# A change to a kernel

A Trainium2 kernel in raw Bass. Each change is traced through the code before it is run; then its result is given, and at the end why.

## The inputs

From the reference program:

~~~python
kernel_name = 'mk_vit_tower_d1_tok_img256_r4_731083'
~~~

The reference program's inputs, by name, type and shape:

~~~text
x: float32 [64, 1, 224, 224]
L0_tok_weight: float32 [1600, 64]
L0_tok_bias: float32 [64]
L0_attn_w_qkv: float32 [192, 64]
L0_attn_b_qkv: float32 [192]
L0_attn_w_proj: float32 [64, 64]
L0_attn_b_proj: float32 [64]
L0_attn_scale: float32 []
L0_attn_riem_scale: float32 []
L0_attn_grassman_scale: float32 []
L0_attn_bn_gamma: float32 [24]
L0_attn_bn_beta: float32 [24]
L0_attn_bn_mean: float32 [24]
L0_attn_bn_var: float32 [24]
L0_attn_conv_w: float32 [8, 24]
L0_attn_conv_b: float32 [8]
L0_ffn_router_w1: float32 [64, 32]
L0_ffn_router_b1: float32 [32]
L0_ffn_router_w2: float32 [32, 6]
L0_ffn_router_b2: float32 [6]
L0_ffn_expert_w1: float32 [6, 64, 64]
L0_ffn_expert_b1: float32 [6, 64]
L0_ffn_expert_w2: float32 [6, 64, 64]
L0_ffn_expert_b2: float32 [6, 64]
L0_ffn_expert_w3: float32 [6, 64, 64]
L0_ffn_expert_b3: float32 [6, 64]
~~~

## The kernel

This version passes the check below. Parts that the changes do not touch are left out, as marked.

~~~python
from contextlib import ExitStack
import concourse.bass as bass
from concourse import mybir
B, IMG = 64, 224
PH, PW, SH, SW = 64, 25, 64, 12
NH = (IMG - PH) // SH + 1
NW = (IMG - PW) // SW + 1
N = NH * NW
C, H = 64, 8
D = C // H
E, RH = 6, 32
EPS = 1e-5
PAIRS = B // 2
COLS = PAIRS * N
GROUPS = 4
GP = PAIRS // GROUPS
GN = GP * N
NC4 = 4
NI = 8
QB = (N + NI - 1) // NI
HI = H * NI
QM = (QB + 1) * NI
XW = SW * (NW - 1) + PW
SP = GP // 2
SN = SP * N
STEPS = 2 * GROUPS
STRIPS = SP * NH
# ... lines 28 to 37 left out
TOK = WO * C
TT = 2 * N
VW = H * 4 * D
BESIDE = 10
LATE, LATE_AT = 9, 11
T2 = PAIRS // 2
BP = PAIRS // 2
BT = T2 // 2
# ... lines 46 to 52 stand in the diff
                    ("ident", 128), ("eye64", 64), ("center", 128), ("avg", 128), ("headmask", H), ("eye8", D * D),
                    ("wq", 128), ("wk", 128), ("wv_a", C), ("wv_b", C),
                    ("conv", 3 * HI), ("wproj", 128), ("wr1", 2 * RH), ("wr2", 2 * E), ("b3", 128), ("erow", EW),
                    ("w1", 3 * 128), ("w2", 3 * 128), ("w3", 3 * C)]:
        where[name] = (at, at + n)
        at += n
    return where, at
# ... lines 60 to 64 left out
def vit_tower_kernel(nc, x, wpack, out):
# ... lines 66 to 71 left out
    with ExitStack() as ctx:
        def sb(name, shape, dtype=f32):
            return ctx.enter_context(nc.sbuf_tensor(name, shape, dtype))
        PS = ctx.enter_context(nc.psum_tensor("banks", [128, 8 * 512], f32))
        bank = [PS[:, 512 * i:512 * (i + 1)] for i in range(8)]
        def bank_pair(i, rows, n):
            return PS[0:rows, 512 * i:512 * (i + 2)].rearrange("p (r c) -> p r c", r=2)[:, :, 0:n]
        W = sb("weights", [128, NCOLS - TOK])
        taps = sb("taps", [128, 2 * TOK])
        def w(name, rows=128):
            a, b = COL[name]
            return W[0:rows, a - TOK:b - TOK]
        def tap(u, r):
            a = (0 if u % 2 == r else TOK) + (u // 2) * C
            return taps[64 * r:64 * r + 64, a:a + C]
        def vec(name, rows=128, n=1):
            a = COL["vec"][0] - TOK + VEC[name]
            return W[0:rows, a:a + n]
        ident = w("ident")
        h_sb = sb("h", [128, COLS])
        q_sb = sb("q", [128, COLS + 8])
        k_sb = sb("k", [128, COLS])
        n_sb = sb("normed", [128, COLS])
        KBD = sb("kbd", [128, PAIRS * 2 * N])
        VBD = sb("vbd", [128, PAIRS * VW])
        xc = sb("centered", [128, 2 * GN])
        sq = sb("square", [128, 2 * GN])
        var_eps = sb("var_eps", [TT, 2 * GROUPS * 8])
        rstd = sb("rstd", [TT, 2 * GROUPS * 8])
        minus_half = sb("minus_half", [128, 8])
        tokens_qk = sb("tokens_qk", [64, 2 * 4 * 128])
        grams_0 = sb("grams_0", [128, 8 * C + D * 32])
        atop = sb("first_tokens", [128, D * 32])
        convw = sb("convw", [2 * HI, 3 * HI])
        mixc = sb("mixc", [2 * HI, 16])
        qbd = [sb(f"qbd{u}", [128, QB * HI]) for u in range(2)]
        stash = sb("values_late", [128, LATE * 2 * N])
        ones = sb("ones", [128, 3 * 2 * D])
        perm = sb("perm", [128, 128])
        wproj = sb("wproj_heads", [128, 128])
        bproj = sb("bproj_values", [128, 1])
        pr = [sb(f"probs{u}", [128, NC4 * 128]) for u in range(2)]
        pixels_sb = [sb("pixels0", [128, RAWS * XG]), sb("pixels1", [128, ROWS * BG])]
# ... lines 115 to 126 stand in the diff
            return pixels_sb[0][:, (e % RAWS) * XG:(e % RAWS + 1) * XG]
        def phases(g):
            return pixels_sb[1][:, (g % ROWS) * BG:(g % ROWS + 1) * BG].rearrange("p (u s k c) -> p u s k c", u=SW, s=2, k=2)
        at = [0]
        def part(b, n):
            a = at[0]
            at[0] += n
            assert at[0] <= (RAWS * XG, ROWS * BG)[b], at[0]
            return pixels_sb[b][:, a:a + n]
        qk_tok = [tokens_qk[0:N, u * 512:(u + 1) * 512] for u in range(2)]
        gmask = [grams_0[:, u * 4 * C:(u + 1) * 4 * C] for u in range(2)]
        cgram = grams_0[:, 8 * C:8 * C + D * 32]
        aug = part(0, 4 * D * 3 * D)
        etmp = part(0, 4 * D * 2 * D)
        small = part(0, 256)
        linv = part(0, 4 * D * D)
        ik = part(0, 2 * D * D)
        iqk = part(0, 4 * D * D)
        zcols = part(0, D * BP)
        prods = part(0, D // 2 * 4 * D * D)
        mmat = part(0, 4 * D * D)
        bdm = part(0, BP * 128)
        at[0] = 0
        h1 = [hidden[:, u * 2 * GN:(u + 1) * 2 * GN] for u in range(2)]
        h2 = [part(0, 3 * GN) for _ in range(4)]
        osb = part(0, T2 * 2 * C)
        at[0] = 0
        er = [part(1, 3 * 2 * NC4 * N) for _ in range(2)]
        tb = [part(1, 2 * NC4 * N) for _ in range(2)]
        pts = [part(1, H * QM) for _ in range(2)]
        rmax = [part(1, 8) for _ in range(2)]
        rmaxc = [part(1, 8) for _ in range(2)]
# ... lines 159 to 165 stand in the diff
        outt = [part(1, GN) for _ in range(2)]
        S = {n: ctx.enter_context(nc.semaphore(n)) for n in """
            w_embed w_rest w_late pix0 pix1 pix2 pix3 pix4 pix5 pix6 pix7 taps_done sort_v sort_a raw_pads embed gelu_done prep prep_pow
            half_s xc_done sq_done cen_mm var_mm eps_s pow_s bc_mm xn_done
            zero_vbd zero_bdm pads
            q_mm k_mm q_done k_done kbd_k tok_tr v_mm qk_tok_done v_tok_done
            gram_mm gmask_done cgram_done atop_cp atop_mm g_mm aug_done elim pivots table qr_pow lu linv_done sel_mm
            mstep z_mm ik_cp sel_cp z_cp bd_done kp_mm kp_done cvec_mm cvec
# ... lines 174 to 188 stand in the diff
            return buf[:, (g % 2) * GN:(g % 2 + 1) * GN]
        def to_phases(eng, copy, e, lo, hi, done):
            g, k = divmod(e, 2)
            eng.wait_ge(S[f"pix{e}"], 16 * 6)
            eng.wait_ge(S["raw_pads"], 1)
            if g >= ROWS:
                eng.wait_ge(S["embed"], g - ROWS + 1)
            src = raw(e).rearrange("p (s c u) -> p u s c", s=2, u=SW)
            copy(phases(g)[:, lo:hi, :, k, :], src[:, lo:hi]).then_inc(S[done], 1)
        def norm_parts(buf, g, tag=""):
            a = (GROUPS * (tag == "2") + g) * 8
            return buf[:, a:a + 8]
        @block.sync
        def _(sp):
            early = COL["wproj"][0]
            sp.dma_start(taps[:, 0:TOK], wpack[:, 0:TOK]).then_inc(S["w_embed"], 16)
            for e in range(STEPS):
                if e >= RAWS:
                    sp.wait_ge(S["sort_v"], e - RAWS + 1)
                    sp.wait_ge(S["sort_a"], e - RAWS + 1)
                dst = raw(e).rearrange("p (a c) -> p a c", a=STRIPS)
                for s in range(2):
                    b0 = s * PAIRS + e * SP
                    src = x[b0:b0 + SP, 0, 0:2 * SH, 0:XW].rearrange("b r c -> r b c")
                    sp.dma_start(dst[:, HS * s:HS * s + SP, 0:XW], src).then_inc(S[f"pix{e}"], 16)
                    for r in range(2):
                        src = x[b0 + 2 * r:b0 + 2 * r + 2, 0, 2 * SH:3 * SH, 0:XW].rearrange("b r c -> r b c")
                        sp.dma_start(dst[64 * r:64 * r + 64, HS * s + SP:HS * s + HS, 0:XW], src).then_inc(S[f"pix{e}"], 16)
# ... lines 217 to 239 stand in the diff
                    r0 = half * COLS + g * GN
                    sp.dma_start(outf[r0:r0 + GN, :].rearrange("(t p) c -> p t c", p=TT),
                                 tiles[:, half]).then_inc(S["stored"], 16)
            sp.wait_ge(S["stored"], 16 * 2 * GROUPS)
        @block.gpsimd
        def _(pool):
            pool.memset(pixels_sb[0][:, :].rearrange("p (a c) -> p a c", c=PER * SW)[:, :, XW:], 0.0).then_inc(S["raw_pads"], 1)
            pool.memset(minus_half[:, :], -0.5).then_inc(S["half_s"], 1)
            pool.memset(VBD[:, :], 0.0).then_inc(S["zero_vbd"], 1)
# ... lines 249 to 262 left out
            def inverse_std(g, tag=""):
                pool.wait_ge(S[f"eps{tag}_s"], g + 1)
                pool.tensor_tensor(norm_parts(rstd, g, tag), norm_parts(var_eps, g, tag), minus_half[0:TT, 0:8],
# ... lines 266 to 281 left out
            def block_queries(s, u, wait):
# ... lines 283 to 287 left out
                pool.tensor_tensor(qbd[u][:, :].rearrange("p (c h i) -> p c h i", c=QB, h=H),
                                   qv.unsqueeze(2).to_broadcast([128, QB, H, NI]),
                                   w("headmask").unsqueeze(1).unsqueeze(3).to_broadcast([128, QB, H, NI]),
                                   ALU.mult).then_inc(S["qbd_ready"], 1)
            def second_products():
# ... lines 293 to 298 left out
                for j in range(J):
                    pool.tensor_tensor(prods[:, j * 256:(j + 1) * 256].rearrange("p (h c a) -> p h c a", h=4, c=D),
                                       iqv[:, :, j, :].unsqueeze(3).to_broadcast([128, 4, D, D]),
                                       ikv[:, :, j, :].unsqueeze(2).to_broadcast([128, 4, D, D]),
                                       ALU.mult).then_inc(S["mstep"], 1)
# ... lines 304 to 310 left out
            def second_blocks():
# ... lines 312 to 315 left out
                for g in range(2):
                    for half in range(2):
                        r = slice(64 * half, 64 * half + 64)
                        dst = bdm[r, g * GP * 128:(g + 1) * GP * 128].rearrange("p (a c) -> p a c", c=128)
                        pool.tensor_tensor(dst[:, :, 64 * half:64 * half + 64].rearrange("p a (h c) -> p a h c", c=D),
                                           z[r, g * GP:(g + 1) * GP, :].unsqueeze(2).to_broadcast([64, GP, H, D]),
                                           w("headmask")[r].unsqueeze(1).unsqueeze(3).to_broadcast([64, GP, H, D]),
                                           ALU.mult).then_inc(S["bd_done"], 1)
# ... lines 324 to 335 left out
            inverse_std(3)
            first_eight(1)
            pool.wait_ge(S["atop_cp"], 4)
            keys(1)
            pool.wait_ge(S["kbd_k"], GROUPS)
            pool.wait_ge(S["w_rest"], 16)
# ... lines 342 to 357 stand in the diff
                    second_products()
                elif s == 14:
                    second_blocks()
                    pool.wait_ge(S["bd_done"], 8)
                elif s == 25:
                    inverse_std(0, "2")
# ... lines 364 to 370 left out
        def _(act):
            def squares_ln(g):
# ... lines 373 to 375 left out
                nc.scalar.activation(slot(sq, g), bank[2][:, 0:GN], ACT.Square).then_inc(S["sq_done"], 1)
            def squares_ln2(g):
# ... lines 378 to 380 left out
                nc.scalar.activation(slot(sq, g), slot(xc, g), ACT.Square).then_inc(S["sq2_done"], 1)
            def center(g):
                if g >= 2:
                    act.wait_ge(S["xn_done"], g - 1)
                nc.scalar.activation(slot(xc, g), bank[2][:, 0:GN], ACT.Copy).then_inc(S["xc_done"], 1)
# ... lines 386 to 390 left out
            def act_copy(dst, src):
                return nc.scalar.activation(dst, src, ACT.Copy)
            def sort(e):
                to_phases(act, act_copy, e, DVE_PHASES[e], SW, "sort_a")
            def gelu(g):
                act.wait_ge(S["w_rest"], 16)
                act.wait_ge(S["embed"], g + 1)
                for r in range(2):
                    src = bank[r][:, 0:2 * EN].rearrange("p (e a j) -> p e a j", e=2, j=NW)
                    dst = h_sb[:, gcols(g)].rearrange("p (e a i j) -> p e a i j", e=2, a=SP, i=NH)
# ... lines 401 to 412 left out
            def value_tokens(g):
                act.wait_ge(S["zero_vbd"], 1)
                act.wait_ge(S["v_mm"], g + 1)
                for half in range(2):
                    r = slice(64 * half, 64 * half + N)
                    nc.scalar.activation(vbd[r, g * GP:(g + 1) * GP, :, half, 0:D],
                                         bank[6][r, :].rearrange("p (a h d) -> p a h d", a=GP, d=D),
                                         ACT.Copy).then_inc(S["v_tok_done"], 1)
            def qk_tokens(t):
# ... lines 422 to 424 left out
                nc.scalar.activation(qk_tok[t % 2], bank[4 + t % 2][0:N, :], ACT.Copy).then_inc(S["qk_tok_done"], 1)
            def grass_keys(b):
                for g in (2 * b, 2 * b + 1):
                    act.wait_ge(S["kp_mm"], g + 1)
                    nc.scalar.activation(kbd[:, g * GP:(g + 1) * GP, 1, :],
                                         bank[KEY_BANKS[b][g % 2]][:, 0:GN].rearrange("p (a n) -> p a n", n=N),
                                         ACT.Copy).then_inc(S["kp_done"], 1)
# ... lines 432 to 434 left out
            nc.scalar.activation(taps[0:64, TOK:2 * TOK], taps[64:128, 0:TOK], ACT.Copy).then_inc(S["taps_done"], 1)
# ... lines 436 to 479 left out
            def squares(s, u, wait):
# ... lines 481 to 486 left out
                nc.scalar.activation(e, src.rearrange("p g (c k n) -> p g c k n", k=2, n=N)[:, :, :, 0, :],
                                     ACT.Copy).then_inc(S["sq3"], 1)
                nc.scalar.activation(r, src, ACT.Square).then_inc(S["sq3"], 1)
            def exponentials(s, u, wait):
# ... lines 491 to 493 left out
                dst = pr[u][:, :].rearrange("p (c g n) -> p (c g) n", g=2, n=64)[:, :, 0:N]
                nc.scalar.activation(dst, tb[u].rearrange("p (a n) -> p a n", n=N),
                                     ACT.Exp).then_inc(S["exp_s"], 1)
            def keys_out(s, u, wait):
                act.wait_ge(S["tr_s"], s + 1)
                if wait:
                    act.wait_ge(S["av_s"], s - 1)
                nc.scalar.activation(pts[u][0:64 + N, :].rearrange("p (h x i) -> p x h i", h=H, i=NI)[:, 0:QB],
                                     bank[4][0:64 + N, 0:QB * HI].rearrange("p (x h i) -> p x h i", x=QB, h=H),
                                     ACT.Copy).then_inc(S["pt_s"], 1)
            def values_out(s):
                act.wait_ge(S["av_s"], s + 1)
                nc.scalar.activation(stash[:, s * 2 * N:(s + 1) * 2 * N].rearrange("p (k n) -> p k n", k=2),
                                     bank[5][:, 0:128].rearrange("p (k n) -> p k n", k=2)[:, :, 0:N], ACT.Copy).then_inc(S["stash_s"], 1)
            def step(s, u, steady=False):
# ... lines 509 to 512 left out
                if steady or s < PAIRS:
                    squares(s, u, steady or s >= 2)
                if 3 <= s < LATE + 3:
                    values_out(s - 3)
            def swap_halves():
                act.wait_ge(S["w_late"], 16)
                b2 = W[:, COL["vec"][0] - TOK + VEC["b2_0"]:COL["vec"][0] - TOK + VEC["b2_0"] + 3]
                for half in range(2):
                    r, other = slice(64 * half, 64 * half + 64), slice(64 * (1 - half), 64 * (1 - half) + 64)
                    nc.scalar.activation(w3s[r, :], w("w3")[other, :], ACT.Copy).then_inc(S["swapped"], 1)
                    nc.scalar.activation(b2s[r, :], b2[other, :], ACT.Copy).then_inc(S["swapped"], 1)
                act.wait_ge(S["swapped"], 4)
            def projection_weights():
                act.wait_ge(S["wproj_mm"], 1)
                nc.scalar.activation(wproj[:, :], bank[6][:, 0:128], ACT.Copy).then_inc(S["wproj_done"], 1)
                nc.scalar.activation(bproj[:, :], bank[6][:, 128:129], ACT.Identity, bias=vec("bproj")).then_inc(S["wproj_done"], 1)
            def router_hidden(b):
                for g in (2 * b, 2 * b + 1):
                    act.wait_ge(S["rh_mm"], g + 1)
                    nc.scalar.activation(slot(rh, g)[0:2 * RH], bank[6 + g % 2][0:2 * RH, 0:GN], ACT.Relu,
                                         bias=vec("br1", 2 * RH)).then_inc(S["rh_done"], 1)
            def router_logits(b):
                for g in (2 * b, 2 * b + 1):
# ... lines 536 to 538 left out
                    nc.scalar.activation(slot(lg, g)[0:2 * E], bank[6 + g % 2][0:2 * E, 0:GN], ACT.Identity,
                                         bias=vec("br2", 2 * E)).then_inc(S["lg_done"], 1)
            def router_exp(b, k):
                act.wait_ge(S["route"], b * ROUTE_ALL + (ROUTE_LOGITS, ROUTE_TOP)[k])
                nc.scalar.activation(rt[(1, 5)[k]][0:TT, :], rt[(0, 4)[k]][0:TT, :], ACT.Exp).then_inc(S["route_exp"], 1)
            def weights_out(b):
                for g in (2 * b, 2 * b + 1):
# ... lines 546 to 557 stand in the diff
                    act.wait_ge(S["l2"], m - 1)
                nc.scalar.activation(h1[m % 2].rearrange("p (i n) -> p i n", i=2), bank_pair(0, 128, GN), ACT.Relu,
                                     bias=vec(f"b1_{m % 3}")).then_inc(S["h1_done"], 1)
            def hidden_second(m):
                g, j = divmod(m, 3)
                act.wait_ge(S["l2"], m + 1)
                if g >= 2:
                    act.wait_ge(S["third"], 3 * (g - 1))
# ... lines 566 to 568 left out
                nc.scalar.activation(a[lo, cols], bank[2][lo, 0:GN], ACT.Relu, bias=vec(f"b2_{j}")[lo]).then_inc(S["h2a_done"], 1)
                nc.scalar.activation(a[hi, cols], bank[3][hi, 0:GN], ACT.Relu, bias=vec(f"b2_{j}")[hi]).then_inc(S["h2a_done"], 1)
                if m < SHARED:
                    nc.scalar.activation(b[hi, cols], bank[2][hi, 0:GN], ACT.Relu, bias=b2s[hi, j:j + 1]).then_inc(S["h2b_act"], 1)
            def tiles_out(g):
                act.wait_ge(S["out_tr"], g + 1)
                nc.scalar.activation(osb[0:TT, g * 8 * C:(g + 1) * 8 * C], output_bank(g)[0:TT, 0:8 * C],
                                     ACT.Copy).then_inc(S["tiles_out"], 1)
# ... lines 577 to 586 left out
            nc.scalar.activation(iqk, bank[6][:, 0:256], ACT.Copy).then_inc(S["sel_cp"], 1)
            steady(step, 11, 13)
            act.wait_ge(S["z_mm"], 2)
            nc.scalar.activation(zcols, bank[7][:, 0:D * BP], ACT.Copy).then_inc(S["z_cp"], 1)
# ... lines 591 to 644 left out
        def _(dve):
# ... lines 646 to 652 left out
            def center2(g):
# ... lines 654 to 656 left out
                nc.vector.tensor_copy(slot(xc, g), bank[6 + g % 2][:, 0:GN]).then_inc(S["xc2_done"], 1)
# ... lines 658 to 661 left out
            def scale_ln(g):
                dve.wait_ge(S["bc_mm"], g + 1)
                dve.wait_ge(S["xc_done"], g + 1)
                nc.vector.tensor_tensor(n_sb[:, gcols(g)], slot(xc, g), bank[3][:, 0:GN], ALU.mult).then_inc(S["xn_done"], 1)
# ... lines 666 to 673 left out
            def gram_blocks(t):
# ... lines 675 to 680 left out
                nc.vector.tensor_tensor(gm, bank[GRAM_BANKS[t]][:, 0:4 * C].rearrange("p (a h d) -> p a h d", a=4, d=D),
                                        w("headmask").unsqueeze(1).unsqueeze(3).to_broadcast([128, 4, H, D]),
                                        ALU.mult).then_inc(S["gmask_done"], 1)
# ... lines 684 to 686 left out
            A = aug.rearrange("p (h d c) -> p h d c", h=4, d=D)
# ... lines 688 to 694 left out
            def qr_load(b):
# ... lines 696 to 699 left out
                nc.vector.tensor_copy(A[:, :, :, 2 * D:3 * D],
                                      w("eye8").rearrange("p (d c) -> p d c", d=D).unsqueeze(1)
                                      .to_broadcast([128, 4, D, D])).then_inc(S["aug_done"], 1)
# ... lines 703 to 709 left out
            def eliminate(j):
# ... lines 711 to 717 left out
                rows = A[:, :, j + 1:D, j + 1:j + 17]
# ... lines 719 to 744 left out
            def signed_inverse(b):
# ... lines 746 to 748 left out
                nc.vector.tensor_tensor(linv.rearrange("p (h j c) -> p h j c", h=4, j=D), A[:, :, :, 2 * D:3 * D],
                                        sg.rearrange("p (h d) -> p h d", h=4).unsqueeze(3).to_broadcast([128, 4, D, D]),
                                        ALU.mult).then_inc(S["linv_done"], 1)
            def q_times_k(b):
# ... lines 753 to 757 left out
                for j in range(J):
                    nc.vector.tensor_tensor(prods[:, j * 256:(j + 1) * 256].rearrange("p (h c a) -> p h c a", h=4, c=D),
                                            iqv[:, :, j, :].unsqueeze(3).to_broadcast([128, 4, D, D]),
                                            ikv[:, :, j, :].unsqueeze(2).to_broadcast([128, 4, D, D]),
                                            ALU.mult).then_inc(S["mstep"], 1)
# ... lines 763 to 769 left out
            def block_m(b):
# ... lines 771 to 773 left out
                for g in range(2):
                    for half in range(2):
                        r = slice(64 * half, 64 * half + 64)
                        dst = bdm[r, g * GP * 128:(g + 1) * GP * 128].rearrange("p (a c) -> p a c", c=128)
                        nc.vector.tensor_tensor(dst[:, :, 64 * half:64 * half + 64].rearrange("p a (h c) -> p a h c", c=D),
                                                z[r, g * GP:(g + 1) * GP, :].unsqueeze(2).to_broadcast([64, GP, H, D]),
                                                w("headmask")[r].unsqueeze(1).unsqueeze(3).to_broadcast([64, GP, H, D]),
                                                ALU.mult).then_inc(S["bd_done"], 1)
# ... lines 782 to 839 left out
            def row_max(s, u, wait):
# ... lines 841 to 848 left out
                nc.vector.scalar_tensor_tensor(tb[u].rearrange("p (r a n) -> p r a n", r=2, n=N), a, cvec,
                                               rmaxc[u].rearrange("p (r a) -> p r a", r=2).unsqueeze(3)
                                               .to_broadcast([128, 2, 4, N]),
                                               ALU.add, ALU.subtract).then_inc(S["sub_s"], 1)
            def normalise(s, u):
                dve.wait_ge(S["av_s"], s + 1)
                nc.vector.reciprocal(rsum[u], bank[5][:, 64:64 + N]).then_inc(S["rsum_s"], 1)
                dve.wait_ge(S["rsum_s"], s - LATE + 1)
                nc.vector.tensor_tensor(n_sb[:, ds(s * N, N)], bank[5][:, 0:N], rsum[u], ALU.mult).then_inc(S["on_s"], 1)
            def normalise_late(s):
# ... lines 859 to 862 left out
                nc.vector.tensor_tensor(n_sb[:, s * N:(s + 1) * N], num, den, ALU.mult).then_inc(S["late_s"], 1)
# ... lines 864 to 872 left out
            def hidden_second(m):
                g, j = divmod(m, 3)
                dve.wait_ge(S["l2"], m + 1)
                if g >= 2:
                    dve.wait_ge(S["third"], 3 * (g - 1))
                dve.wait_ge(S["swapped"], 4)
                for r, at in ((slice(0, 64), 3), (slice(64, 128), 2))[0:1 if m < SHARED else 2]:
                    nc.vector.tensor_scalar(h2[2 * (g % 2) + 1][r, j * GN:(j + 1) * GN], bank[at][r, 0:GN],
                                            b2s[r, j:j + 1], 0.0, ALU.add, ALU.max).then_inc(S["h2b_dve"], 1)
# ... lines 882 to 890 left out
            def link_r(ins):
                link(ins, "route")
            pv, rank, ge = v3(rt[2]), v3(rt[3]), v3(rt[6])
            def route_logits(b):
                lt = bank[6][0:TT, 0:NR].rearrange("p (t e) -> p t e", e=E)
# ... lines 896 to 898 left out
                link_r(nc.vector.reduce_max(r1[0][0:TT, :], lt, AX))
                link_r(nc.vector.tensor_tensor(v3(rt[0]), lt, bc(r1[0]), ALU.subtract))
                link_r(nc.vector.memset(rt[3][0:TT, :], 0.0))
                assert count["route"] == b * ROUTE_ALL + ROUTE_LOGITS
            def route_rank(b, part):
                if part == 1:
                    return route_top(b)
                dve.wait_ge(S["route_exp"], 2 * b + 1)
                link_r(nc.vector.reduce_sum(r1[1][0:TT, :], v3(rt[1]), AX))
                link_r(nc.vector.reciprocal(r1[1][0:TT, :], r1[1][0:TT, :]))
                link_r(nc.vector.tensor_tensor(v3(rt[2]), v3(rt[1]), bc(r1[1]), ALU.mult))
                rank_shifts(1, 3)
            def rank_shifts(lo, hi):
                for s in range(lo, hi):
                    link_r(nc.vector.tensor_tensor(ge[:, :, s:E], pv[:, :, 0:E - s], pv[:, :, s:E], ALU.is_ge))
                    link_r(nc.vector.tensor_tensor(rank[:, :, s:E], rank[:, :, s:E], ge[:, :, s:E], ALU.add))
                    link_r(nc.vector.scalar_tensor_tensor(rank[:, :, 0:E - s], rank[:, :, 0:E - s], 1.0,
                                                          ge[:, :, s:E], ALU.add, ALU.subtract))
            def route_top(b):
                rank_shifts(3, E)
                link_r(nc.vector.reduce_max(r1[2][0:TT, :], pv, AX))
                link_r(nc.vector.tensor_tensor(v3(rt[4]), pv, bc(r1[2]), ALU.subtract))
                assert count["route"] == b * ROUTE_ALL + ROUTE_TOP
            def route_weights(b):
                link_r(nc.vector.tensor_scalar(rt[3][0:TT, :], rt[3][0:TT, :], 2.0, None, ALU.is_lt))
                dve.wait_ge(S["route_exp"], 2 * b + 2)
                link_r(nc.vector.tensor_tensor(rt[6][0:TT, :], rt[5][0:TT, :], rt[3][0:TT, :], ALU.mult))
# ... lines 926 to 952 stand in the diff
                    dve.wait_ge(S["out_tr"], g - 1)
                nc.vector.tensor_tensor(outt[g % 2], output_bank(g)[:, 0:GN], k_sb[:, gcols(g)], ALU.add).then_inc(S["outt_done"], 1)
            def factorise(i):
                if i < D - 1:
                    eliminate(i)
                elif i == D - 1:
                    qr_pivots(1)
                elif i == D:
                    qr_scale(1)
                elif i <= 2 * D:
# ... lines 963 to 976 left out
            for s in range(20, PAIRS + 3):
# ... lines 978 to 980 left out
                elif s == 21:
                    center2(0)
                    center2(1)
                elif s == 22:
# ... lines 985 to 1035 left out
        def _(pe):
# ... lines 1037 to 1104 left out
            def values_of(g):
                pe.wait_ge(S["xn_done"], g + 1)
                if g == 0:
                    pe.wait_ge(S["gmask_done"], BT)
# ... lines 1109 to 1139 left out
            def first_rows(b):
# ... lines 1141 to 1144 left out
                else:
                    pe.wait_ge(S["gmask_done"], 2 * BT)
                to_rows(bank[2 + 4 * b], atop).then_inc(S["atop_mm"], 1)
            def gram_rows(b):
                pe.wait_ge(S["cgram_done"], (b + 1) * BT)
                pe.wait_ge(S["xn_done"], 2 * (b + 1))
                to_rows(bank[3 + 4 * b], cgram).then_inc(S["g_mm"], 1)
            def select_q_and_k(b):
                pe.wait_ge(S["linv_done"], b + 1)
                if b == 0:
                    pe.wait_ge(S["gelu_done"], 4 * GROUPS)
                else:
                    pe.wait_ge(S["v_tok_done"], 2 * GROUPS)
# ... lines 1158 to 1263 left out
            pe.wait_ge(S["kbd_k"], GROUPS)
            pe.wait_ge(S["v_tok_done"], 4)
            pe.wait_ge(S["gelu_done"], 4 * GROUPS)
# ... lines 1267 to 1269 left out
            def all_dots(s, u, wait):
# ... lines 1271 to 1273 left out
                for c in range(NC4):
                    for r in range(2):
                        x = block_at(c, r)
                        for g in range(2):
                            rows = slice(64 * g, 64 * g + 64)
# ... lines 1279 to 1282 left out
            def mixing(s, u, wait):
# ... lines 1284 to 1288 left out
                for k in range(3):
                    src = e if k == 0 else d[:, k - 1]
                    for c in range(2):
                        for r in range(2):
                            to = r if c == 0 else 1 - r
# ... lines 1294 to 1306 left out
            def values(s, u, wait):
                pe.wait_ge(S["pt_s"], s + 1)
                if wait and s <= LATE:
                    pe.wait_ge(S["stash_s"], s)
                elif wait:
                    pe.wait_ge(S["on_s"], s - LATE)
# ... lines 1313 to 1319 left out
                last.then_inc(S["av_s"], 1)
# ... lines 1321 to 1333 left out
            def project(b):
                pe.wait_ge(S["on_s"], (b + 1) * BP - LATE)
                pe.wait_ge(S["late_s"], LATE)
                pe.wait_ge(S["wproj_done"], 2)
                for g in (2 * b, 2 * b + 1):
                    if b == 1:
                        pe.wait_ge(S["wt_done"], 2)
# ... lines 1341 to 1359 left out
            def router_logits(b):
                for g in (2 * b, 2 * b + 1):
                    pe.wait_ge(S["rh_done"], g + 1)
                    nc.tensor.matmul(bank[6 + g % 2][0:2 * E, 0:GN], w("wr2", 2 * RH), slot(rh, g)[0:2 * RH],
                                     start=True, stop=True).then_inc(S["lg_mm"], 1)
            def router_transposes(b):
                pe.wait_ge(S["lg_done"], 2 * b + 2)
                for t in range(BT):
                    last = nc.tensor.transpose(bank[6][0:TT, t * 2 * E:(t + 1) * 2 * E], lg[0:2 * E, t * TT:(t + 1) * TT],
                                               ident[0:2 * E, 0:2 * E])
# ... lines 1370 to 1380 stand in the diff
                pe.wait_ge(S["xn2_done"], g + 1)
                pe.wait_ge(S["h1_done"], m)
                for c in range(2):
                    for r in range(2):
                        rows = slice(64 * r, 64 * r + 64)
                        last = nc.tensor.matmul(bank[r][64 * c:64 * c + 64, 0:GN],
                                                w("w1")[rows, j * 128 + 64 * c:j * 128 + 64 * c + 64],
                                                q_sb[rows, gcols(g)], start=True, stop=True)
                last.then_inc(S["l1"], 1)
            def layer2(m):
                j = m % 3
                pe.wait_ge(S["h1_done"], m + 1)
                pe.wait_ge(S["h2a_done"], 2 * m)
                pe.wait_ge(S["h2b_act"], min(m, SHARED))
                pe.wait_ge(S["h2b_dve"], m + max(0, m - SHARED))
                for i in range(2):
                    for k in range(2):
                        rows = slice(64 * k, 64 * k + 64)
                        to = i if k == 0 else 1 - i
                        last = nc.tensor.matmul(bank[2 + k][64 * to:64 * to + 64, 0:GN],
# ... lines 1401 to 1432 stand in the diff
                    wk = w("w3") if half == 0 else w3s
                    last = nc.tensor.matmul(output_bank(g)[64 * half:64 * half + 64, 0:GN], wk[:, j * C:(j + 1) * C],
                                            h2[(2 * g + half) % 4][:, j * GN:(j + 1) * GN], start=False, stop=(j == 2))
                last.then_inc(S["third"], 1)
            def output_tiles(g):
                pe.wait_ge(S["outt_done"], g + 1)
                for t in range(4):
                    last = nc.tensor.transpose(output_bank(g)[0:TT, t * 2 * C:(t + 1) * 2 * C], outt[g % 2][:, t * TT:(t + 1) * TT], ident)
                last.then_inc(S["out_tr"], 1)
# ... lines 1442 to 1463 left out
            for s in range(20, PAIRS + 3):
                step(s, s % 2)
                if s in after:
                    after[s](0)
                elif s == PAIRS + 1:
                    layer1(0)
                elif s == PAIRS + 2:
# ... lines 1471 to 1495 stand in the diff
            layer1(5)
            output_tiles(0)
            layer2(5)
            layer1(6)
            third_layer(3)
            third_layer(4)
            layer2(6)
            layer1(7)
            third_layer(5)
            layer2(7)
            layer1(8)
            route_weights(1)
            output_tiles(1)
            for m in range(8, 12):
# ... lines 1510 to 1518 stand in the diff
            output_tiles(2)
            third_layer(10)
            third_layer(11)
            output_tiles(3)
def _pack(np, f):
    P = np.zeros((128, NCOLS), np.float32)
# ... lines 1525 to 1527 left out
    tok = f["L0_tok_weight"].reshape(PH, PW, C)
    ta = at("tok").reshape(128, WO, C)
    for w in range(PW):
        v, par = divmod(w, 2)
# ... lines 1532 to 1538 left out
    for i, n in enumerate(("bq", "bk", "bv")):
        V[:, VEC[n]] = rep(bqkv[i * C:(i + 1) * C], 2)
    V[:, VEC["bproj"]] = rep(f["L0_attn_b_proj"], 2)
    V[0:2 * RH, VEC["br1"]] = rep(f["L0_ffn_router_b1"], 2)
    V[0:2 * E, VEC["br2"]] = rep(f["L0_ffn_router_b2"], 2)
# ... lines 1544 to 1555 left out
    for half in range(2):
# ... lines 1557 to 1567 left out
        for part in range(2):
# ... lines 1569 to 1580 left out
    for k in range(3):
        for i in range(NI):
            rows = at("conv")[i:HI:NI]
# ... lines 1584 to 1599 left out
~~~

## The check

Each version is built for the chip and then run in the instruction-level simulator with its race detector on. The run must end, and the outputs must be finite and agree with the reference within bounds. A version can fail by a data race, a semaphore race, a deadlock, NaN or inf, wrong values, a read of memory that it has not written, or a refusal by the build. The simulator fills memory that was never written with NaN and refuses most reads of bytes that still belong to an earlier tile.

## Change 1, to the kernel above

~~~diff
--- before.py
+++ after.py
@@ -46,7 +46,7 @@
 EW = 2 * E
 ROUTE_LOGITS = 3
 ROUTE_TOP = ROUTE_LOGITS + 3 + 3 * (E - 1) + 2
-ROUTE_ALL = ROUTE_TOP + 9
+ROUTE_ALL = ROUTE_TOP + 5
 def _columns():
     at, where = 0, {}
     for name, n in [("tok", TOK), ("vec", 32),
@@ -115,12 +115,10 @@
         hidden = sb("hidden", [128, 2 * 2 * GN])
         w3s = sb("w3_swapped", [128, 3 * C])
         b2s = sb("b2_swapped", [128, 3])
-        wt = sb("weights_t", [2 * EW, 2 * GN], f32r)
-        wrows = sb("weight_rows", [EW, GN])
-        wdram = [nc.dram_tensor(f"weight_rows_{b}_dram", (EW, GN), f32, kind="Internal").ap() for b in range(2)]
-        wsp = KBD[:, 0:2 * 3 * GN]
+        wt = sb("weights_t", [EW, 2 * GN])
+        wdram = [nc.dram_tensor(f"weight_rows_{g}_dram", (EW, GN), f32, kind="Internal").ap() for g in range(GROUPS)]
+        wsp = [KBD[:, 0:2 * 3 * GN], VBD[:, 0:2 * 3 * GN]]
         spare = sb("spare", [128, 4])
-        erows = sb("erows", [2 * EW, EW * C], f32r)
         kbd = KBD[:, :].rearrange("p (a k n) -> p a k n", a=PAIRS, k=2)
         vbd = VBD[:, :].rearrange("p (a h g d) -> p a h g d", a=PAIRS, h=H, g=4)
         def raw(e):
@@ -159,7 +157,6 @@
         rsum = [part(1, N) for _ in range(2)]
         rh = part(1, 2 * GN)
         lg = part(1, 2 * GN)
-        whl = part(1, T2 * 2 * EW)
         NR = 2 * E * BT
         rt = [part(1, NR) for _ in range(7)]
         r1 = [part(1, 2 * BT) for _ in range(4)]
@@ -174,15 +171,13 @@
             qbd_ready dots sq3 mix rmax_s rmaxc_s sub_s exp_s tr_s pt_s av_s rsum_s on_s stash_s late_sum late_s
             perm_done wproj_mm wproj_done proj_mm h_attn xc2_done sq2_done cen2_mm var2_mm eps2_s pow2_s bc2_mm xn2_done
             rh_mm rh_done lg_mm lg_done lt_mm route route_exp wt_mm wt_done
-            erows_done swapped l1 h1_done l2 h2a_done h2b_act h2b_dve wrows_out wsp_in spread scaled third outt_done out_tr tiles_out stored
+            swapped l1 h1_done l2 h2a_done h2b_act h2b_dve wrows_out wsp_in scaled third outt_done out_tr tiles_out stored
             """.split()}
         block = ctx.enter_context(nc.Block())
         outf = out[:, :, :].rearrange("b n c -> (b n) c")
         def gcols(g):
             return slice(g * GN, (g + 1) * GN)
         SHARED = 8
-        def spread_bank(m, half):
-            return bank[4 + half if m >= 6 else 4]
         def output_bank(g):
             return bank[(5, 5, 6, 7)[g]]
         def slot(buf, g):
@@ -217,23 +212,28 @@
                 if e == 3:
                     sp.dma_start(W[:, 0:early - TOK], wpack[:, TOK:early]).then_inc(S["w_rest"], 16)
             sp.dma_start(W[:, early - TOK:], wpack[:, early:NCOLS]).then_inc(S["w_late"], 16)
-            def spread_rows(b):
-                sp.wait_ge(S["wt_done"], 2 * b + 2)
-                sp.dma_start(wdram[b], wrows[:, :]).then_inc(S["wrows_out"], 16)
-                sp.wait_ge(S["wrows_out"], 16 * (b + 1))
-                if b == 0:
+            def spread_rows(g):
+                sp.wait_ge(S["wt_done"], g + 1)
+                sp.dma_start(wdram[g], slot(wt, g)).then_inc(S["wrows_out"], 16)
+                sp.wait_ge(S["wrows_out"], 16 * (g + 1))
+                if g == 0:
                     sp.wait_ge(S["dots"], PAIRS)
+                elif g == 1:
+                    sp.wait_ge(S["av_s"], PAIRS)
                 else:
-                    sp.wait_ge(S["scaled"], 12)
+                    sp.wait_ge(S["scaled"], 6 * (g - 1))
                 for half in range(2):
                     for k in range(2):
                         e = E * half + (k if half == 0 else 1 - k)
-                        rows = wdram[b][e:E * (half + 1):2, :].unsqueeze(0).to_broadcast([64, 3, GN])
-                        to = wsp[64 * k:64 * k + 64, half * 3 * GN:(half + 1) * 3 * GN]
+                        rows = wdram[g][e:E * (half + 1):2, :].unsqueeze(0).to_broadcast([64, 3, GN])
+                        to = wsp[g % 2][64 * k:64 * k + 64, half * 3 * GN:(half + 1) * 3 * GN]
                         sp.dma_start(to.rearrange("p (j n) -> p j n", j=3), rows).then_inc(S["wsp_in"], 16)
+            spread_rows(0)
+            spread_rows(1)
             for g in range(GROUPS):
-                if g < 2:
-                    spread_rows(g)
+                if g == 1:
+                    spread_rows(2)
+                    spread_rows(3)
                 sp.wait_ge(S["tiles_out"], g + 1)
                 tiles = osb[0:TT, g * 4 * 2 * C:(g + 1) * 4 * 2 * C].rearrange("p (t h c) -> p h t c", h=2, c=C)
                 for half in range(2):
@@ -342,16 +342,7 @@
             pool.wait_ge(S["w_late"], 16)
             for s in range(PAIRS):
                 block_queries(s, s % 2, s >= 2)
-                if s == 22:
-                    er_ = erows.rearrange("p (i j k c) -> p i j k c", i=2, j=3, k=2)
-                    we = w("erow", 2 * EW).rearrange("p (i j k) -> p i j k", i=2, j=3)
-                    for k in range(2):
-                        for i in range(2):
-                            pool.tensor_copy(er_[:, i, :, k, :],
-                                             we[:, i, :, k if i == 0 else 1 - k].unsqueeze(2).to_broadcast([2 * EW, 3, C]))\
-                                .then_inc(S["erows_done"], 1)
-                    pool.wait_ge(S["erows_done"], 4)
-                elif s == 16:
+                if s == 16:
                     pool.tensor_copy(perm[:, :].rearrange("p (h g d) -> p g h d", h=H, g=2),
                                      ident.rearrange("p (g h d) -> p g h d", g=2, h=H)).then_inc(S["perm_done"], 1)
                 elif s == 12:
@@ -546,12 +537,8 @@
                     act.wait_ge(S["wt_mm"], g + 1)
                     if g >= 2:
                         act.wait_ge(S["third"], 3 * (g - 1))
-                    if g % 2 == 0:
-                        nc.scalar.activation(slot(wt, g), bank[6][0:2 * EW, 0:GN], ACT.Copy).then_inc(S["wt_done"], 1)
-                        continue
-                    if g >= 2:
-                        act.wait_ge(S["wrows_out"], 16)
-                    nc.scalar.activation(wrows[:, :], bank[7][0:EW, 0:GN], ACT.Copy).then_inc(S["wt_done"], 1)
+                        act.wait_ge(S["wrows_out"], 32)
+                    nc.scalar.activation(slot(wt, g), bank[6 + g % 2][0:EW, 0:GN], ACT.Copy).then_inc(S["wt_done"], 1)
             def hidden_first(m):
                 act.wait_ge(S["l1"], m + 1)
                 if m >= 2:
@@ -926,27 +913,18 @@
                 link_r(nc.vector.reduce_sum(r1[3][0:TT, :], v3(rt[6]), AX))
                 link_r(nc.vector.reciprocal(r1[0][0:TT, :], r1[3][0:TT, :]))
                 link_r(nc.vector.tensor_tensor(v3(rt[0]), v3(rt[6]), bc(r1[0]), ALU.mult))
-                dst = whl[0:TT, b * BT * EW:(b + 1) * BT * EW].rearrange("p (t k e) -> p t k e", k=2, e=EW)
-                wv, tv, dv = (rt[i][0:TT, 0:4 * EW].rearrange("p (t e) -> p t e", e=EW) for i in range(3))
-                link_r(nc.vector.tensor_scalar(tv, wv, 4097.0, None, ALU.mult))
-                link_r(nc.vector.tensor_tensor(dv, tv, wv, ALU.subtract))
-                link_r(nc.vector.tensor_tensor(dst[:, :, 0, :], tv, dv, ALU.subtract))
-                link_r(nc.vector.tensor_tensor(dst[:, :, 1, :], wv, dst[:, :, 0, :], ALU.subtract))
                 assert count["route"] == (b + 1) * ROUTE_ALL
             def scale(m, half):
                 g, j = divmod(m, 3)
-                if g % 2 == 0:
-                    dve.wait_ge(S["spread"], 2 * (m - 3 * (g // 2)) + half + 1)
-                else:
-                    dve.wait_ge(S["wsp_in"], 64 * (g // 2 + 1))
+                dve.wait_ge(S["wsp_in"], 64 * (g + 1))
                 if half == 0:
                     dve.wait_ge(S["h2a_done"], 2 * m + 2)
                 else:
                     dve.wait_ge(S["h2b_act"], min(m + 1, SHARED))
                     dve.wait_ge(S["h2b_dve"], m + 1 + max(0, m + 1 - SHARED))
                 a = h2[2 * (g % 2) + half][:, j * GN:(j + 1) * GN]
-                by = spread_bank(m, half)[:, 0:GN] if g % 2 == 0 else wsp[:, (3 * half + j) * GN:(3 * half + j + 1) * GN]
-                nc.vector.tensor_tensor(a, a, by, ALU.mult).then_inc(S["scaled"], 1)
+                nc.vector.tensor_tensor(a, a, wsp[g % 2][:, (3 * half + j) * GN:(3 * half + j + 1) * GN], ALU.mult)\
+                    .then_inc(S["scaled"], 1)
             def add_residual(g):
                 dve.wait_ge(S["third"], 3 * (g + 1))
                 if g >= 2:
@@ -1370,11 +1348,11 @@
                 last.then_inc(S["lt_mm"], 1)
             def route_weights(b):
                 pe.wait_ge(S["route"], (b + 1) * ROUTE_ALL)
-                for k in range(2):
+                for g in (2 * b, 2 * b + 1):
                     for t in range(4):
-                        n = (2, 1)[k] * EW
-                        part_ = whl[0:TT, (4 * b + t) * n:(4 * b + t + 1) * n] if k == 0 else rt[0][0:TT, (4 + t) * n:(5 + t) * n]
-                        last = nc.tensor.transpose(bank[6 + k][0:n, t * TT:(t + 1) * TT], part_, ident[0:TT, 0:TT])
+                        tt = 4 * (g % 2) + t
+                        last = nc.tensor.transpose(bank[6 + g % 2][0:EW, t * TT:(t + 1) * TT],
+                                                   rt[0][0:TT, tt * EW:(tt + 1) * EW], ident[0:TT, 0:TT])
                     last.then_inc(S["wt_mm"], 1)
             def layer1(m):
                 g, j = divmod(m, 3)
@@ -1401,32 +1379,15 @@
                                                 w("w2")[rows, j * 128 + 64 * k:j * 128 + 64 * k + 64],
                                                 h1[m % 2][rows, i * GN:(i + 1) * GN], start=True, stop=True)
                 last.then_inc(S["l2"], 1)
-            def spread(m, half):
-                g, j = divmod(m, 3)
-                if m == 0 and half == 0:
-                    pe.wait_ge(S["on_s"], PAIRS - LATE)
-                    pe.wait_ge(S["erows_done"], 4)
-                if j == 0:
-                    pe.wait_ge(S["wt_done"], g + 1)
-                if g < 2:
-                    pe.wait_ge(S["scaled"], 2 * m + half)
-                elif m == 6 and half == 0:
-                    pe.wait_ge(S["scaled"], 6)
-                elif m == 6:
-                    pe.wait_ge(S["tiles_out"], 2)
-                else:
-                    pe.wait_ge(S["scaled"], 2 * m + half - 1)
-                col = (E * half + 2 * j) * C
-                nc.tensor.matmul(spread_bank(m, half)[:, 0:GN], erows[:, col:col + 128], slot(wt, g),
-                                 start=True, stop=True).then_inc(S["spread"], 1)
             def third_layer(m):
                 g, j = divmod(m, 3)
                 if j == 0:
-                    if g == 1:
+                    if g == 0:
+                        pe.wait_ge(S["on_s"], PAIRS - LATE)
+                    elif g == 1:
                         pe.wait_ge(S["tiles_out"], 1)
-                    rows = slot(wt, g).bitcast(f32) if g % 2 == 0 else wrows[:, :]
-                    n = 2 * EW if g % 2 == 0 else EW
-                    nc.tensor.matmul(output_bank(g)[:, 0:GN], w("b3", n), rows, start=True, stop=False)
+                    pe.wait_ge(S["wt_done"], g + 1)
+                    nc.tensor.matmul(output_bank(g)[:, 0:GN], w("b3", EW), slot(wt, g), start=True, stop=False)
                 pe.wait_ge(S["scaled"], 2 * m + 2)
                 pe.wait_ge(S["swapped"], 4)
                 for half in range(2):
@@ -1471,25 +1432,19 @@
                     layer2(0)
             layer1(1)
             project(1)
-            spread(0, 0)
             layer2(1)
             center2(1)
             layer1(2)
-            spread(0, 1)
             variance2(1)
-            spread(1, 0)
             layer2(2)
             layer1(3)
-            spread(1, 1)
             broadcast2(1)
             third_layer(0)
             third_layer(1)
             layer2(3)
             router_hidden(1)
             layer1(4)
-            spread(2, 0)
             router_logits(1)
-            spread(2, 1)
             third_layer(2)
             layer2(4)
             router_transposes(1)
@@ -1510,9 +1465,6 @@
                 layer2(m)
                 if m < 11:
                     layer1(m + 1)
-                if m < 11:
-                    spread(m - 2, 0)
-                    spread(m - 2, 1)
                 if m >= 9:
                     third_layer(m - 3)
             third_layer(9)
~~~

### Trace

1. Hunks in order.
- `ROUTE_ALL` becomes `ROUTE_TOP + 5`.
- `wt` becomes f32 `[EW, 2 * GN]`. `wrows` and `erows` go. `wdram` has four tensors, and `wsp` is a pair, over KBD and over VBD.
- `whl` goes.
- The semaphores `erows_done` and `spread` go, as does `spread_bank`.
- Sync: `spread_rows` runs per group, on `wt_done`, `wrows_out`, `dots`, `av_s`, `scaled` and `wsp_in`. Calls 0 and 1 come first; calls 2 and 3 come before the store of g=1.
- Pool: the `erows` copies at s == 22 go.
- Scalar `weights_out`: one copy per group from bank 6 or 7, and a `wrows_out` wait of 32.
- Vector: four link instructions go; `scale` always reads `wsp[g % 2]` after `64 * (g + 1)`.
- PE: `route_weights` transposes per group. `spread` goes, and `third_layer` takes the `on_s` and `wt_done` waits.
- The PE order loses its `spread` calls.

2. Numbers: NH = 3, NW = 17, N = 51, PAIRS = 32, GN = 8·51 = 408, TT = 102, EW = 12, BT = 8, LATE = 9, COLS = 1632.

3. Route count. `route_weights` on Vector now links `is_lt`, mult, `reduce_sum`, reciprocal and mult: five. `ROUTE_TOP + 5` agrees with the assert.

4. Shapes. `wsp` takes 2·3·408 = 2448 columns. KBD has 32·2·51 = 3264, and VBD has 32·256 = 8192. `rt[0]` has NR = 2·6·8 = 96 = 8·12 columns; `tt` runs over 0..3 for even g and 4..7 for odd g, ending at column 96. A transpose gives 12 rows × 102, and four fill 408 columns, within one 512-word bank. The row picks for half 1 are `7:12:2` and `6:12:2`, three rows each. Matmul operands `w("b3", 12)` and `slot(wt, g)` both span 12 partitions in f32. Memory use shrinks. All legal.

5. Do the old readers finish before the broadcasts overwrite KBD and VBD? KBD is read by `all_dots`; g=0 waits `dots` ≥ 32. VBD feeds `values`; g=1 waits `av_s` ≥ 32, incremented by the last matmul of each step, and matmuls complete in program order. For g=2, `scaled` ≥ 6 means both halves of m = 0..2 have been read from `wsp[0]`. For g=3, `scaled` ≥ 12 covers m = 3..5 on `wsp[1]`. The reuse is guarded.

6. Reuse of `wt`. Slot 0 is rewritten for g=2 after `third` ≥ 3 and `wrows_out` ≥ 32; slot 1 for g=3 after `third` ≥ 6. Sync waits `wrows_out` 16 before it can issue the second store, and the third store needs `wt_done` ≥ 3, which lies beyond the Scalar wait. So 32 can only mean stores 0 and 1. This semaphore is clean.

7. Which waits vanished with `spread`? First `wt_done` ≥ 1 before `center2(1)`, which may reuse banks 6 and 7. `project(1)`, earlier on PE, still has `pe.wait_ge(S["wt_done"], 2)`, so both copies have left those banks. Next `on_s` ≥ 23 before bank 5 is overwritten: `third_layer(0)` now has it, and `project(1)` already needs 32 − 9 = 23. `erows_done` has no remaining consumer. For g=2, bank 6 is overwritten after `wt_done` ≥ 3; for g=3, bank 7 after ≥ 4.

8. Does rewriting `rt[0]` for b=1 overtake PE reads for b=0? Vector's waits in `route_logits` are in lines left out. It consumes the b=1 logits, whose transposes follow `route_weights(0)` in dataflow. The old code already read `rt[0]` for the second half of the block, so a covering wait is plausible, but it is not printed.

9. Deadlock? Sync reaches `spread_rows(2)` after `tiles_out` ≥ 1, from `output_tiles(0)` on PE. It then needs `wt_done` 3, from PE's `route_weights(1)`, and `scaled` 6. `spread_rows(3)` needs `wt_done` 4, whose copy waits `third` ≥ 6; `third_layer(5)` precedes `route_weights(1)` on PE. `scaled` 12 needs `wsp_in` 128 from call 1, already issued. `third_layer(6)`, at m = 9, needs `wt_done` 3 and `scaled` 14, hence `wsp_in` 192 from call 2. No cycle shows in the printed order; the Scalar and Vector bodies are partly left out.

10. Now `wsp_in`. Call 0 issues four DMAs, each adding 16: total 64. Vector's `scale(0, 0)` waits `64 * (0 + 1)` = 64 and reads `wsp[0]`. Does anything hold call 1's four DMAs until those 64 have arrived? Call 1 waits `wt_done` ≥ 2, issues the store of `wdram[1]`, then waits `wrows_out` ≥ 32 and `av_s` ≥ 32. `wt_done` comes from Scalar, `av_s` from PE, and `wrows_out` from the two stores. None follows from a wait on `wsp_in`.

11. Does the common sync queue order them? The Trainium skill's page "DMA: Bandwidth & Descriptors" says completion is not FIFO per issuing engine, and that with two DMAs in flight sharing one semaphore a wait for the first can pass on the second's engine completions. Each broadcast moves 64·3·408·4 = 313,344 bytes, so four move about 1.25 MB, and an overlap with call 1 is realistic. For example, 60 increments from call 0 plus 4 from call 1 satisfy 64 while part of `wsp[0]` is unwritten.

12. Did the earlier arrangement have it? Call b=1 waited `scaled` ≥ 12, which required the odd-group `scale(3..5)` to have passed `wsp_in` ≥ 64. That chain is gone for call 1. Elsewhere the code separates such streams: `pix0`..`pix7` have one semaphore each, and only the final total is waited on for `stored`.

13. The next pair: call 2 waits `scaled` ≥ 6, which implies `wsp_in` ≥ 64 passed but not 128. Its DMAs can therefore mix with call 1's at the wait for 128. Call 3 waits `scaled` ≥ 12, so 128 has passed, yet nothing requires 192, and the wait for 192 can be met by call 3's increments. The flaw recurs at each group.

14. Weighing. Arithmetic, banks, buffer reuse and counts hold in the printed lines. The one fault is the shared `wsp_in`, where the waits for 64, 128 and 192 can each be met by a later group's increments. A consequence would be an unordered read of `wsp`, but the root and first report would be the semaphore. The forecast is a semaphore race at `scale`'s `wsp_in` wait. The doubt is whether the detector treats same-queue increments as ordered.

Verdict before the run: it fails with a semaphore race (chance of passing: 27 in 100).

### Result

The version failed with a semaphore race.

~~~text
SemaphoreRace: SP (I-125) increments semaphore 210:wsp_in from 64 to 80 and is not ordered after DVE (I-1905)'s wait for it >= 64, which can be met by SP (I-117) (incremented it to 16), SP (I-118) (incremented it to 32), SP (I-119) (incremented it to 48), SP (I-120) (incremented it to 64) and also by SP (I-118) (incremented it to 32), SP (I-119) (incremented it to 48), SP (I-120) (incremented it to 64) and this update: on hardware the wait may pass after either.
~~~

## Trying a fix

Steps 10 to 13 found this: I-125, call 1's first broadcast, lifts `wsp_in` from 64 to 80 unordered with `scale`'s wait for 64. Each `wsp` buffer needs its own semaphore; `scaled` then orders call 2 after call 0's waits and call 3 after call 1's.

~~~diff
--- before.py
+++ after.py
@@ -172,5 +172,5 @@
             perm_done wproj_mm wproj_done proj_mm h_attn xc2_done sq2_done cen2_mm var2_mm eps2_s pow2_s bc2_mm xn2_done
             rh_mm rh_done lg_mm lg_done lt_mm route route_exp wt_mm wt_done
-            swapped l1 h1_done l2 h2a_done h2b_act h2b_dve wrows_out wsp_in scaled third outt_done out_tr tiles_out stored
+            swapped l1 h1_done l2 h2a_done h2b_act h2b_dve wrows_out wsp_in0 wsp_in1 scaled third outt_done out_tr tiles_out stored
             """.split()}
         block = ctx.enter_context(nc.Block())
@@ -228,5 +228,5 @@
                         rows = wdram[g][e:E * (half + 1):2, :].unsqueeze(0).to_broadcast([64, 3, GN])
                         to = wsp[g % 2][64 * k:64 * k + 64, half * 3 * GN:(half + 1) * 3 * GN]
-                        sp.dma_start(to.rearrange("p (j n) -> p j n", j=3), rows).then_inc(S["wsp_in"], 16)
+                        sp.dma_start(to.rearrange("p (j n) -> p j n", j=3), rows).then_inc(S[f"wsp_in{g % 2}"], 16)
             spread_rows(0)
             spread_rows(1)
@@ -917,5 +917,5 @@
             def scale(m, half):
                 g, j = divmod(m, 3)
-                dve.wait_ge(S["wsp_in"], 64 * (g + 1))
+                dve.wait_ge(S[f"wsp_in{g % 2}"], 64 * (g // 2 + 1))
                 if half == 0:
                     dve.wait_ge(S["h2a_done"], 2 * m + 2)
~~~

Each semaphore counts 64 for its first group and 128 for its second. The second group's broadcasts wait for `scaled` 6 or 12, which follows every Vector wait for the first 64, so no later increment can stand in. One semaphore is added where the change removed two, so the total stays below the starting version's. The remaining risk is a second fault hidden in left-out lines, such as the reuse of `rt[0]` or a bank; the printed waits appear to cover it. Chance of passing: 88 in 100.

The patched version passed the check.

The run passes, with the forecast's main point borne out. The patch cures the fault: each buffer's wait now counts only its own calls, and calls 0 and 1 may still overlap. It adds no wait and gives up no part of the change. That `scaled` 6 and 12 mark whole groups rests on the order of the `scale` calls, in left-out lines. The remark before the run that the printed waits appear to cover the reuse of `rt[0]` was too strong, since the Vector wait for it is not printed. The patched version was not run on a chip.

## Why change 1 failed

The deciding rule comes from the detector: an increment that a `>=` wait did not count, but that could stand in for one that it did, must be ordered after the wait or after the increments that it counted. Before the change, the second call's `scaled` ≥ 12 gave that order on one semaphore. The Trainium skill's DMA page reports the same effect on trn2 as stale partitions, so a chip could multiply by unwritten or old bytes (not run).

The trace in hindsight. The forecast was right. Steps 10 and 11 decided it, and step 12 named the lost protection. Recounting finds steps 13 and 14 wrong about the wait for 128. Call 2 also needs `wt_done` ≥ 3, whose Scalar copy follows `route_weights(1)`; on PE that comes after `third_layer(5)`, which waits for `scaled` ≥ 12. So call 2 is issued only after Vector has passed its waits for 128. Group 3's wait for 256 is the full total and no later call can fill it. Step 13's "The flaw recurs at each group" is therefore too wide: only the waits for 64 and 192 are open. The numbers hold: 64·3·408·4 is 313,344 bytes, and `ROUTE_TOP + 5` fits five links. Step 8 rested on left-out Vector waits, and step 9 was partly blind in the Scalar and Vector bodies. The result settles step 14's doubt, since the detector does not treat same-queue increments as ordered. The patched version keeps the lines of steps 5, 8 and 9, apart from the `wsp_in` names and counts, and passed, so the check found no fault there. The race at the wait for 192 was not reported, and the patch separates calls 2 and 3 too.

To carry over. When one transfer round becomes several on a shared DMA semaphore, check for every partial wait that the next round's first DMA is issued only after that wait has passed, or only after the increments that it counts have arrived. Waits that guard the buffers, such as `av_s` here, need not provide this order.
